# A change to a kernel

A Trainium2 kernel in raw Bass for eight cores. Each change is traced through the code before it is run; then its result is given, and at the end why.

## The reference

~~~python
import numpy as np
import jax
import jax.numpy as jnp
def _softmax(x, axis=-1):
    return jax.nn.softmax(x, axis=axis)
def _gelu(x):
    return jax.nn.gelu(x, approximate=True)
def _silu(x):
    return jax.nn.silu(x)
def _sigmoid(x):
    return jax.nn.sigmoid(x)
def _layernorm(x, axis=-1, eps=1e-05):
    m = jnp.mean(x, axis=axis, keepdims=True)
    v = jnp.var(x, axis=axis, keepdims=True)
    return (x - m) / jnp.sqrt(v + eps)
def _scatter_add(tgt, idx, src, axis=0):
    return tgt.at[idx].add(src)
def _segment_sum(src, seg, n):
    return jax.ops.segment_sum(src, seg, n)
kernel_name = 'mk_recurrent_d1_jaxref_r4_aa565d'
def setup_inputs(seed: int=0):
    np.random.seed(seed)
    _w = jnp.asarray
    def _L0_attn_setup():
        import jax, jax.numpy as jnp
        import numpy as np
        DIM = 512
        N_HEADS = 32
        N_KV_HEADS = 8
        HEAD_DIM = DIM // N_HEADS
        ROPE_BASE = 10000.0
        BATCH = 2
        SEQ = 512
        def _rope_cos_sin(seq_len, dtype=jnp.float32):
            inv_freq = 1.0 / ROPE_BASE ** (jnp.arange(0, HEAD_DIM, 2, dtype=jnp.float32) / HEAD_DIM)
            pos = jnp.arange(seq_len, dtype=jnp.float32)
            freqs = pos[:, None] * inv_freq[None, :]
            return (jnp.cos(freqs).astype(dtype), jnp.sin(freqs).astype(dtype))
        def _apply_rope(x, cos, sin):
            cos = cos[None, None, :, :]
            sin = sin[None, None, :, :]
            x_even = x[..., ::2]
            x_odd = x[..., 1::2]
            rot_even = x_even * cos - x_odd * sin
            rot_odd = x_even * sin + x_odd * cos
            out = jnp.stack((rot_even, rot_odd), axis=-1)
            return out.reshape(x.shape)
        key = jax.random.key(seed)
        ks = jax.random.split(key, 5)
        s = 0.02
        return {'x': jax.random.normal(ks[0], (BATCH, SEQ, DIM), dtype=jnp.float32), 'wq': jax.random.normal(ks[1], (DIM, N_HEADS * HEAD_DIM), dtype=jnp.float32) * s, 'wk': jax.random.normal(ks[2], (DIM, N_KV_HEADS * HEAD_DIM), dtype=jnp.float32) * s, 'wv': jax.random.normal(ks[3], (DIM, N_KV_HEADS * HEAD_DIM), dtype=jnp.float32) * s, 'wo': jax.random.normal(ks[4], (DIM, DIM), dtype=jnp.float32) * s}
    _L0_attn_in = _L0_attn_setup()
    def _L0_ffn_setup():
        import jax, jax.numpy as jnp
        import numpy as np
        key = jax.random.key(seed)
        k1, k2, k3, k4 = jax.random.split(key, 4)
        B, S, D_IN, D_OUT = (4, 1024, 512, 512)
        x = jax.random.normal(k1, (B, S, D_IN), dtype=jnp.float32)
        weight = jax.random.normal(k2, (D_OUT, D_IN), dtype=jnp.float32) * 0.02
        scale_weight = jax.random.uniform(k3, (D_OUT,), dtype=jnp.float32, minval=0.5, maxval=1.5)
        bias = jax.random.normal(k4, (D_OUT,), dtype=jnp.float32) * 0.02
        return {'x': x, 'weight': weight, 'scale_weight': scale_weight, 'bias': bias}
    _L0_ffn_in = _L0_ffn_setup()
    _d = {'L0_attn_x': _L0_attn_in['x'], 'L0_attn_wq': _L0_attn_in['wq'], 'L0_attn_wk': _L0_attn_in['wk'], 'L0_attn_wv': _L0_attn_in['wv'], 'L0_attn_wo': _L0_attn_in['wo'], 'L0_ffn_weight': _L0_ffn_in['weight'], 'L0_ffn_scale_weight': _L0_ffn_in['scale_weight'], 'L0_ffn_bias': _L0_ffn_in['bias']}
    _x0 = _d['L0_attn_x']
    _d['L0_attn_x'] = jax.random.normal(jax.random.fold_in(jax.random.key(seed), 1), (8, 1024, 512), dtype=_x0.dtype)
    del _x0
    return _d
def reference(L0_attn_x, L0_attn_wq, L0_attn_wk, L0_attn_wv, L0_attn_wo, L0_ffn_weight, L0_ffn_scale_weight, L0_ffn_bias):
    def _L0_attn_ref(x, wq, wk, wv, wo):
        import jax, jax.numpy as jnp
        import numpy as np
        DIM = 512
        N_HEADS = 32
        N_KV_HEADS = 8
        HEAD_DIM = DIM // N_HEADS
        ROPE_BASE = 10000.0
        BATCH = 2
        SEQ = 512
        def _rope_cos_sin(seq_len, dtype=jnp.float32):
            inv_freq = 1.0 / ROPE_BASE ** (jnp.arange(0, HEAD_DIM, 2, dtype=jnp.float32) / HEAD_DIM)
            pos = jnp.arange(seq_len, dtype=jnp.float32)
            freqs = pos[:, None] * inv_freq[None, :]
            return (jnp.cos(freqs).astype(dtype), jnp.sin(freqs).astype(dtype))
        def _apply_rope(x, cos, sin):
            cos = cos[None, None, :, :]
            sin = sin[None, None, :, :]
            x_even = x[..., ::2]
            x_odd = x[..., 1::2]
            rot_even = x_even * cos - x_odd * sin
            rot_odd = x_even * sin + x_odd * cos
            out = jnp.stack((rot_even, rot_odd), axis=-1)
            return out.reshape(x.shape)
        b, s, _ = x.shape
        q = (x @ wq).reshape(b, s, N_HEADS, HEAD_DIM).transpose(0, 2, 1, 3)
        k = (x @ wk).reshape(b, s, N_KV_HEADS, HEAD_DIM).transpose(0, 2, 1, 3)
        v = (x @ wv).reshape(b, s, N_KV_HEADS, HEAD_DIM).transpose(0, 2, 1, 3)
        cos, sin = _rope_cos_sin(s, x.dtype)
        q = _apply_rope(q, cos, sin)
        k = _apply_rope(k, cos, sin)
        rep = N_HEADS // N_KV_HEADS
        if rep > 1:
            k = jnp.repeat(k, rep, axis=1)
            v = jnp.repeat(v, rep, axis=1)
        scores = jnp.einsum('bhqd,bhkd->bhqk', q, k) / HEAD_DIM ** 0.5
        causal = jnp.tril(jnp.ones((s, s), dtype=bool))
        scores = jnp.where(causal[None, None], scores, -jnp.inf)
        probs = jax.nn.softmax(scores, axis=-1)
        out = jnp.einsum('bhqk,bhkd->bhqd', probs, v)
        out = out.transpose(0, 2, 1, 3).reshape(b, s, DIM)
        return out @ wo
    def _L0_ffn_ref(x, weight, scale_weight, bias):
        import jax, jax.numpy as jnp
        import numpy as np
        w = weight * scale_weight[:, None]
        out = jnp.einsum('bsi,oi->bso', x, w) + bias
        return out
    x = L0_attn_x
    xn = _layernorm(x, axis=-1)
    s = _L0_attn_ref(xn, L0_attn_wq, L0_attn_wk, L0_attn_wv, L0_attn_wo)
    g = _silu(_L0_ffn_ref(xn, L0_ffn_weight, L0_ffn_scale_weight, L0_ffn_bias))
    x = x + s * g
    return x
_drawn_inputs = setup_inputs
def setup_inputs(seed=0):
    import zlib
    import numpy as np
    out = dict(_drawn_inputs(seed))
    spreads = {}
    factors = {'L0_attn_wq': 8.0,
     'L0_attn_wk': 8.0,
     'L0_attn_wv': 8.0,
     'L0_attn_wo': 8.0,
     'L0_ffn_weight': 8.0,
     'L0_ffn_scale_weight': 8.0,
     'L0_ffn_bias': 64.0}
    for name, (base, spread) in spreads.items():
        noise = np.random.default_rng([zlib.crc32(name.encode()), seed]).standard_normal(out[name].shape)
        drawn = base * np.exp(spread * noise) if base else spread * noise
        out[name] = jnp.asarray(drawn.astype(out[name].dtype))
    for name, factor in factors.items():
        out[name] = (out[name] * factor).astype(out[name].dtype)
    return out
~~~

## The kernel

This version passes the check below. Parts that the changes do not touch are left out, as marked.

~~~python
from contextlib import ExitStack
import concourse.bass as bass
from concourse import mybir
F32 = mybir.dt.float32
BF16 = mybir.dt.bfloat16
ALU = mybir.AluOpType
ACT = mybir.ActivationFunctionType
AX = mybir.AxisListType
CORES, S, D = 8, 1024, 512
P = 128
BANK = 512
HD = 16
KV, R = 8, 4
NC = D // P
NT = S // P
HALF = S // 2
HT = NT // 2
EPS = 1e-5
LOWEST = -3.0e38
# ... lines 20 to 25 stand in the diff
LAG = 2
ST_BANKS, BANKS = 3, 4
KROWS = P // 2
QUADS = [(s, kt) for s in range(STEPS) for kt in range(HT * (s // KV + 1))]
FIRST = [min(z for z, q in enumerate(QUADS) if q[0] == s) for s in range(STEPS)] + [len(QUADS)]
NZ = len(QUADS)
DIAGONAL = {z: n for n, z in enumerate(z for z, (s, kt) in enumerate(QUADS) if kt >= HT * (s // KV))}
def columns(z):
# ... lines 34 to 48 stand in the diff
M_LATER = 2
MUL_SLOT = 1
BT_SLOT = 4
REL_ACT = 0.33
# ... lines 53 to 68 stand in the diff
_k = [("C", ("K", 0), c) for c in range(2 * NC)]
PROLOGUE = ([("T", 0), ("T", 1)] + _k[:K_A] + [("T", 2)] + _k[K_A:K_B] + [("T", 3)] + _k[K_B:]
            + projection([("E", 0, 0), ("O", 0, 0), ("E", 0, 1), ("O", 0, 1)])
            + [("WT", 0), ("WT", 1)] + projection([("V", 0)]) + [("WT", 2), ("WT", 3)] + projection([("F", 0)])
            + woven(projection([("F", 1), ("F", 2)])[:A0_CHUNKS], a_units(0))
            + projection([("F", 1), ("F", 2), ("F", 3)])[A0_CHUNKS:M0_AT] + [("M", 0)]
            + woven(projection([("F", 1), ("F", 2), ("F", 3)])[M0_AT:], a_units(1)[:EARLY_A]))
FILL = [[] for _ in range(NZ)]
def spread(ops, first, last):
    for i, o in enumerate(ops):
        FILL[first + i * (last - first) // len(ops)].append(o)
# ... lines 80 to 88 left out
for t in range(HT, NT):
    FILL[0].append(("T", t))
spread(projection([("K", 1), ("E", 1, 0), ("O", 1, 0)]), K1_FIRST, Q_DONE)
spread(projection([("E", 1, 1), ("O", 1, 1), ("V", 1)] + [("F", t) for t in range(HT, NT)]), Q_DONE, FIRST[KV])
# ... lines 93 to 96 left out
       + [("C", ("WP", t), c) for t in range(HT + 2, WHOLE) for c in range(NC - 1)]
       + [("C", ("WF", WHOLE), c) for c in range(TAIL_FROM)], WP_FIRST, NZ)
A_LAST = FIRST[STEPS - 2] + 1
A_RATE = [RATE0] * 2 + [1.0] * (A_LAST - 2)
# ... lines 101 to 107 stand in the diff
        _z += 1
    A_SLOTS[_z].append(_o)
    A_END[_o[1]] = _z
    _done += _c
A_START = {s: min(z for z in range(NZ) if ("A", s, 0) in A_SLOTS[z]) for s in range(2, STEPS)}
O_SLOT = [FIRST[s + 1] - 1 + LAG for s in range(STEPS)]
SMALL, M_SLOT = {}, {}
for s in range(1, STEPS):
    assert A_END[s] + 3 <= FIRST[s], s
    M_SLOT[s] = A_END[s] + (M_LATER if A_END[s] + M_LATER + 3 <= FIRST[s] else 1)
    SMALL.setdefault(M_SLOT[s], []).append(("M", s))
# ... lines 119 to 125 stand in the diff
            done += took(o)
    placed += [(M_AT, o) for o in SMALL.get(z, [])]
    return [o for _, o in sorted(placed, key=lambda e: e[0])]
GROUPS = [(0, 2, NZ - 3), (2, HT, NZ - 1)]
GROUP_OF = {t: g for g, (a, b, _) in enumerate(GROUPS) for t in range(a, b)}
# ... lines 131 to 135 left out
A_READY = {piece: n for n, piece in enumerate([("BT", p) for p in range(KV - 1)]
                                              + [("BT", KV - 1, g) for g in range(len(GROUPS))])}
SLOTS = [slot_ops(z) for z in range(NZ)]
ORDER = PROLOGUE + [o for ops in SLOTS for o in ops] + TAIL
SA_AT = {o: n for n, o in enumerate(o for o in ORDER if o[0] in ("T", "WT", "A", "M") and o not in ACT_T)}
# ... lines 141 to 148 left out
def place_banks():
    now, vector, release = 0, 0, {}
    free, holds = [0] * (BANKS + ST_BANKS), [None] * (BANKS + ST_BANKS)
    cost = {"C": 850, "PV": 900, "ST": 200, "T": 250, "WT": 250, "M": 60}
    for z, ops in [(-1, PROLOGUE)] + list(enumerate(SLOTS)) + [(NZ, TAIL)]:
        inside = 0 <= z < NZ
        if z == FIRST[STEPS - 1] + LAG:
            b = min(range(BANKS), key=lambda i: free[i])
            BANK_OF["last sums"], BEFORE["last sums"], free[b] = b, holds[b], 2e9
# ... lines 158 to 164 stand in the diff
            if piece not in BANK_OF:
                b = min(range(BANKS + (ST_BANKS if o[:2] == ("A", 0) else 0)), key=lambda i: free[i])
                now = max(now, min(free[b], now + 600))
                BANK_OF[piece], BEFORE[piece], holds[b] = b, holds[b], piece
            b = BANK_OF[piece]
            if o[0] == "C":
                free[b] = 1e9 if inside or o[2] < LAST_CHUNK[piece] else now + 3500
                if inside and o[2] == LAST_CHUNK[piece]:
                    after = len(SLOTS[z + 1]) if z + 1 < NZ else 1
# ... lines 174 to 180 stand in the diff
ACT_SIDE, DVE_SIDE, POOL_SIDE, SP_SIDE = ({z: [] for z in range(NZ + 6)} for _ in range(4))
TILE_JOBS = {0: (("K", 0),), 3: (("K", 1),)}
for hf in range(2):
    for i in range(2):
# ... lines 185 to 187 left out
for m in (3, 4, 5):
    for job in TILE_JOBS[m]:
        ACT_SIDE[JOB_END[job] + 1].append(("EVAC", job))
# ... lines 191 to 213 left out
for kind, tiles in (("W", range(HT)), ("WP", range(HT, WHOLE))):
    for t in tiles:
        z = JOB_END[kind, t]
        DVE_SIDE[z + 1].append((kind, t))
        POOL_SIDE[z + 1].append((kind, t))
        if kind == "W":
            SP_SIDE[z + 3].append(("OUT", t))
for s in range(1, STEPS):
    DVE_SIDE[A_END[s]] += [("S", s, step) for step in range(4 + s // KV)]
    SP_SIDE[M_SLOT[s]].insert(0, ("MLOAD", s))
    if s >= QBUF:
        z = max(FIRST[s - QBUF + 1], STORE_SLOT[4 + (s % KV) // 4] + 1 if s >= KV else 0)
        assert z + 2 <= A_START[s]
# ... lines 227 to 233 stand in the diff
        def psum(name, shape):
            return ctx.enter_context(nc.psum_tensor(name, shape, F32))
        def sem(name):
            return ctx.enter_context(nc.semaphore(name))
        q_parts = nc.dram_tensor("q_parts", [2, 2, 3, 2, P, HALF], BF16, kind="Internal").ap()
        k_parts = nc.dram_tensor("k_parts", [2, 3, 2, KROWS, HALF], BF16, kind="Internal").ap()
        st = psum("st", [P, ST_BANKS, BANK])
        pp = psum("pp", [P, BANKS, BANK])
        o_ps = psum("o_ps", [P, BANK])
        q_stack = sb("q_stack", [P, QBUF, R * HALF], BF16)
        k_stack = sb("k_stack", [P, 2, KV, HALF], BF16)
        probs = sb("probs", [P, PBUF, R, BANK])
        w_qk = sb("w_qk", [P, NC, 5, P])
        w_v = sb("w_v", [P, NC, P])
        w_o = sb("w_o", [P, NC, D])
        w_f = sb("w_f", [P, NC, D])
# ... lines 250 to 256 stand in the diff
        x_t = sb("x_t", [P, NT, D])
        xn = sb("xn", [P, 2, D])
        stats = sb("stats", [P, NT, 6])
        mean_var = sb("mean_var", [P, NT, 2])
        rstd = sb("rstd", [P, NT])
        xn_T = sb("xn_T", [P, NC, HALF])
        ev = sb("ev", [P, 2, 2, HALF])
        turn = sb("turn", [P, 2, 2, HALF])
        parts = sb("parts", [P, 2, 3, 2, HALF], BF16)
        v_ones = sb("v_ones", [P, NT, KV, 2 * HD])
        mp = sb("mp", [P, 2, R, 8])
        m_rest = sb("m_rest", [P, R, HT])
        m_parts = sb("m_parts", [P, 3, R, HT], BF16)
        m_rows = sb("m_rows", [P, P], BF16)
        o_sb = sb("o_sb", [P, 2, HALF])
        r_sum = sb("r_sum", [P, HALF // 32])
        a_pair = sb("a_pair", [P, 2, HALF])
        a_T = sb("a_T", [P, NC, HALF])
        y_f = sb("y_f", [P, 2, D])
        gate = sb("gate", [P, NT, D])
# ... lines 277 to 279 left out
        raw_k = probs[:, 2, 0, :].rearrange("p (c n) -> p c n", c=NC)
        x_loaded = [sem(f"x_loaded{t}") for t in range(NT)]
        wk_loaded, wq_loaded, wv_loaded = sem("wk_loaded"), sem("wq_loaded"), sem("wv_loaded")
# ... lines 283 to 288 stand in the diff
        rstd_done = sem("rstd_done")
        normed = sem("normed")
        pj_full = sem("pj_full")
        act_read = sem("act_read")
        dve_read = sem("dve_read")
        turned = sem("turned")
        turned_copied = sem("turned_copied")
        roped = [sem(f"roped{m}") for m in range(6)]
        part_copied = [sem(f"part_copied{m}") for m in range(6)]
        split = [sem(f"split{m}") for m in range(6)]
        stored = [[sem(f"stored{m}_{c}") for c in range(3 if m in IN_PARTS else 1)] for m in range(6)]
        k_loaded = [sem(f"k_loaded{hf}") for hf in range(2)]
        q_loaded = [sem(f"q_loaded{i}") for i in range(QBUF)]
        m_loaded = [sem(f"m_loaded{i}") for i in range(QBUF)]
        sa_full = sem("sa_full")
        sa_free = sem("sa_free")
        m_step = sem("m_step")
        st_full = sem("st_full")
        exp_done = sem("exp_done")
        masked = sem("masked")
        pv_done = sem("pv_done")
        o_copied = sem("o_copied")
        o_turned = sem("o_turned")
        divided, last_divided = sem("divided"), sem("last_divided")
        a_ready = sem("a_ready")
        r_done = sem("r_done")
        y_done = sem("y_done")
        tanh_done = sem("tanh_done")
        first_gates, gate_done = sem("first_gates"), sem("gate_done")
        added, finished = sem("added"), sem("finished")
        out_stored = sem("out_stored")
        block = ctx.enter_context(nc.Block())
        def wait_read(eng, piece):
            if piece in SA_AT:
                eng.wait_ge(sa_free, SA_AT[piece] + 1)
            elif piece in TURNED:
                eng.wait_ge(turned_copied, TURNED[piece] + 1)
            elif piece in ACT_JOBS:
                eng.wait_ge(act_read, ACT_JOBS.index(piece) + 1)
            else:
                eng.wait_ge(dve_read, DVE_JOBS.index(piece) + 1)
        def bank_of(piece):
            b = BANK_OF[piece]
            return pp[:, b, :] if b < BANKS else st[:, b - BANKS, :]
# ... lines 333 to 336 left out
        def columns_of(op):
            first, last = GROUPS[op[2]][:2] if len(op) > 2 else (0, HT)
# ... lines 339 to 341 left out
        def divide_step(eng, queue, op, done):
# ... lines 343 to 348 left out
            queue.tensor_tensor(blocks(a_pair[:, pair % 2, :], cols)[:, :, side * HD:(side + 1) * HD],
                                blocks(o_t[:, n % 2, :], cols)[:, :, 0:HD],
                                r_sum[:, b, None].to_broadcast([P, b.stop - b.start, HD]), ALU.mult).then_inc(done, 1)
        def wait_turned(eng, piece):
            if piece in TURNED:
                eng.wait_ge(turned, TURNED[piece] + 1)
            else:
                eng.wait_ge(sa_full, SA_AT[piece] + 1)
# ... lines 357 to 362 left out
        def rope_step(eng, queue, m, step, mine):
# ... lines 364 to 376 left out
            else:
# ... lines 378 to 381 left out
                queue.tensor_tensor(ev[rows, b, 1, :], turn[rows, mine, 0, :], turn[rows, mine, 1, :],
                                    ALU.add).then_inc(roped[m], 1)
# ... lines 384 to 390 left out
        def _(sp):
            def side(name):
                kind, n = name[0], name[1]
                if kind == "STORE":
# ... lines 395 to 398 left out
                    if c.stop == 3:
                        sp.wait_ge(split[n], 2)
                    else:
                        sp.wait_ge(part_copied[n], c.stop)
                    sp.dma_start(dst[c].rearrange("c e p t -> p (c e) t"),
                                 parts[rows, n % 2, c].rearrange("p c e t -> p (c e) t")).then_inc(stored[n][c.start], 16)
                elif kind == "KLOAD":
                    src = k_parts[n].rearrange("c e (i h) t -> c (e i) (h t)", i=8)
                    first_row = (0, 3 * HD, 5 * HD)
                    for c in ((2, 1, 0) if len(name) == 2 else name[2]):
                        for done in stored[3 * n][:3 - c]:
                            sp.wait_ge(done, 16)
                        rows = slice(first_row[c], first_row[c] + HD * (3 - c))
                        sp.dma_start(k_stack[rows, n].rearrange("r h t -> r (h t)"),
                                     src[0:3 - c].rearrange("c r t -> r c t")).then_inc(k_loaded[n], 16)
                elif kind == "QLOAD":
                    hf, g = divmod(n, KV)
                    if n >= QBUF:
# ... lines 417 to 422 stand in the diff
                        rows = slice(first_row[c], first_row[c] + HD * (3 - c))
                        sp.dma_start(q_stack[rows, n % QBUF, :],
                                     src[c][:, None, :].to_broadcast([HD, 3 - c, R * HALF])).then_inc(
                                         q_loaded[n % QBUF], 16)
                elif kind == "MLOAD":
                    sp.wait_ge(sa_free, SA_AT["M", n] + 1)
                    for c in range(3):
# ... lines 430 to 435 stand in the diff
                    elif n in POOL_FINAL:
                        sp.wait_ge(added, WHOLE + 1 + POOL_FINAL.index(n))
                    else:
                        sp.wait_ge(finished, [t for t in range(HT, NT) if t not in POOL_FINAL].index(n) + 1)
                    sp.dma_start(out[n * P:(n + 1) * P, :], x_t[:, n, :]).then_inc(out_stored, 16)
            for t in range(2):
                sp.dma_start(x_t[:, t, :], x[t * P:(t + 1) * P, :]).then_inc(x_loaded[t], 16)
            sp.dma_start(raw_k, wk.rearrange("(c p) n -> p c n", p=P)).then_inc(wk_loaded, 16)
            for t in range(2, HT):
                sp.dma_start(x_t[:, t, :], x[t * P:(t + 1) * P, :]).then_inc(x_loaded[t], 16)
            sp.dma_start(raw_q, wq.rearrange("(c p) n -> p c n", p=P)).then_inc(wq_loaded, 16)
            sp.dma_start(cos_sin[0:KROWS, 1, :, :], rope_k[0]).then_inc(table_loaded[1], 16)
            sp.dma_start(cos_sin[:, 0, :, :], rope_q[0]).then_inc(table_loaded[0], 16)
            for t in range(HT, NT):
                sp.dma_start(x_t[:, t, :], x[t * P:(t + 1) * P, :]).then_inc(x_loaded[t], 16)
            with nc.allow_non_contiguous_dma(reason="512 scales, once"):
                sp.dma_start(scale_c[:, :], wscale.rearrange("(c p) -> p c", p=P)).then_inc(wf_loaded, 16)
            sp.dma_start(raw_f, wf.rearrange("(c p) n -> p c n", p=P)).then_inc(wf_loaded, 16)
            sp.dma_start(w_v[:, :, :], wv.rearrange("(c p) n -> p c n", p=P)).then_inc(wv_loaded, 16)
            sp.dma_start(bias_bc[:, :], wbias.rearrange("(a n) -> a n", a=1).to_broadcast([P, D])).then_inc(
                bias_loaded, 16)
            wo_rows = wo.rearrange("(c s h d) n -> s h d c n", c=NC, s=2, h=R)
# ... lines 458 to 467 stand in the diff
            sp.wait_ge(roped[1], 5)
            sp.wait_ge(roped[2], 5)
            sp.dma_start(cos_sin[:, 0, :, :], rope_q[1]).then_inc(table_loaded[0], 16)
# ... lines 471 to 475 left out
            sp.wait_ge(out_stored, 16 * NT)
        @block.tensor
        def _(pe):
            def strips(to, stationary, moving, start, stop):
                for j in range(0, P, 32):
                    mm = nc.tensor.matmul(to[j:j + 32, :], stationary[:, j:j + 32], moving, start=start, stop=stop)
                return mm
            def chunk(job, c):
# ... lines 484 to 498 left out
                if kind == "F":
                    pe.wait_ge(sa_free, SA_AT["WT", c] + 1)
                    mm = strips(pp[:, bank, :], xn_T[:, c, k % HT * P:(k % HT + 1) * P], w_f[:, c, :], start, stop)
                elif kind == "V":
                    if start:
                        pe.wait_ge(wv_loaded, 16)
                    for i in range(NC):
                        mm = strips(pp[:, bank, c * P:(c + 1) * P], xn_T[:, i, c * P:(c + 1) * P], w_v[:, i, :],
                                    i == 0, i == NC - 1)
                elif kind in "KEO":
# ... lines 509 to 511 left out
                    mm = strips(pp[:, bank, tokens], w_qk[:, c % NC, tile, :], xn_T[:, c % NC, tokens], start, stop)
                else:
                    pe.wait_ge(a_ready, 1 + A_READY[{"W": ("BT", c), "WP": ("BT", KV // 2 + c),
                                                     "WF": ("BT", KV // 2 + c) if c < NC - 1 else
                                                           ("BT", KV - 1, GROUP_OF[k % HT])}[kind]])
                    pe.wait_ge(wo_loaded, 16 * 2 * R)
                    mm = strips(pp[:, bank, :], a_T[:, c, k % HT * P:(k % HT + 1) * P], w_o[:, c, :], start, stop)
                if c == LAST_CHUNK[job]:
                    mm.then_inc(pj_full, 1)
            def small(op):
                kind, n = op[0], op[1]
                bank = BANK_OF[op]
                if BEFORE[op]:
# ... lines 525 to 538 stand in the diff
                    for j in range(0, 3 * R * HT, 32):
                        rows = slice(j, min(j + 32, 3 * R * HT))
                        mm = nc.tensor.matmul(pp[rows, bank, 0:P], turned_parts[:, rows], ident16[:, :],
                                              start=True, stop=True)
                    mm.then_inc(sa_full, 1)
                elif kind == "T":
                    pe.wait_ge(normed, n + 1)
                    for c in range(NC):
                        mm = nc.tensor.transpose(pp[:, bank, c * P:(c + 1) * P], xn[:, n % 2, c * P:(c + 1) * P],
                                                 ident[:, :])
                    mm.then_inc(turned if op in TURNED else sa_full, 1)
                else:
                    pe.wait_ge(wf_scaled, NC)
                    for c in range(NC):
                        mm = nc.tensor.transpose(pp[:, bank, c * P:(c + 1) * P], raw_f[:, c, n * P:(n + 1) * P],
                                                 ident[:, :])
                    mm.then_inc(sa_full, 1)
            def scores(z, h):
                s, kt = QUADS[z]
                first, n = columns(z)
                unit = R * z + h
                if z == FIRST[s] and h == 0:
                    pe.wait_ge(m_loaded[s % QBUF], 48 * (s // QBUF + 1))
                if unit >= ST_BANKS:
                    pe.wait_ge(exp_done, unit - ST_BANKS + 1)
                strips(st[:, unit % ST_BANKS, 0:n],
                       k_stack[0:ROWS, kt // HT, s % KV, kt % HT * P:(kt % HT + 1) * P],
                       q_stack[0:ROWS, s % QBUF, h * HALF + first:h * HALF + first + n], True, True).then_inc(st_full, 1)
            def weigh(z):
                s, kt = QUADS[z]
                first, n = columns(z)
                if z == FIRST[s]:
                    wait_read(pe, ("V", s // KV))
# ... lines 572 to 575 left out
                else:
                    pe.wait_ge(exp_done, R * (z + 1))
                if s == STEPS - 1:
                    if z == FIRST[s]:
                        wait_read(pe, BEFORE["last sums"])
                    for g, (a, b, last) in enumerate(GROUPS):
                        a, b = max(a * P, first), b * P
                        if a >= b:
                            continue
                        for h in range(R):
                            mm = nc.tensor.matmul(sums_of(g)[32 * h:32 * h + 32, a:b], v_ones[:, kt, s % KV, :],
                                                  probs[:, z % PBUF, h, a - first:b - first], start=(kt == 0),
                                                  stop=(z == last))
                else:
                    for h in range(R):
                        mm = nc.tensor.matmul(o_ps[32 * h:32 * h + 32, first:first + n], v_ones[:, kt, s % KV, :],
                                              probs[:, z % PBUF, h, 0:n], start=(kt == 0),
                                              stop=(z + 1 == FIRST[s + 1]))
                mm.then_inc(pv_done, 1)
            pe.wait_ge(consts, 4)
# ... lines 596 to 603 stand in the diff
                    weigh(op[1])
                elif op[0] == "C":
                    chunk(op[1], op[2])
                else:
                    small(op)
        @block.vector
        def _(dve):
            def taken(op):
                kind, n = op[0], op[1]
# ... lines 613 to 627 stand in the diff
                    dve.wait_ge(sa_full, before + 1)
                    nc.vector.tensor_copy(m_rows[0:3 * R * HT, :],
                                          got[0:3 * R * HT, 0:P]).then_inc(sa_free, 1)
                elif kind == "T":
                    dve.wait_ge(sa_full, before + 1)
                    nc.vector.tensor_copy(xn_T[:, :, n % HT * P:(n % HT + 1) * P],
                                          got.rearrange("p (c t) -> p c t", c=NC)).then_inc(sa_free, 1)
                else:
                    dve.wait_ge(sa_full, before + 1)
                    nc.vector.tensor_copy(w_f[:, n, :], got).then_inc(sa_free, 1)
            def side(name):
                kind, n = name[0], name[1]
                if kind == "LN":
# ... lines 641 to 643 left out
                    if len(name) == 2 or name[2] == 1:
# ... lines 645 to 647 left out
                        nc.vector.tensor_scalar(mean_var[:, n, 1:2], mean_var[:, n, 1:2], EPS, None,
                                                ALU.add).then_inc(ln_step, 1)
# ... lines 650 to 676 left out
                elif kind == "BT":
# ... lines 678 to 685 left out
                    nc.vector.transpose(a_T[:, n % (KV // 2), cols], a_pair[:, n % 2, cols]).then_inc(a_ready, 1)
                elif kind == "Y":
# ... lines 688 to 693 left out
                    nc.vector.tensor_tensor(y_f[:, n % 2, :], pp[:, bank, :], bias_bc[:, :],
                                            ALU.add).then_inc(dve_read, 1)
                elif kind == "G":
                    dve.wait_ge(tanh_done, n + 1)
                    nc.vector.scalar_tensor_tensor(out=gate[:, n, :], in0=gate[:, n, :], scalar=1.0,
                                                   in1=y_f[:, n % 2, :], op0=ALU.add, op1=ALU.mult).then_inc(gate_done, 1)
                else:
                    bank = BANK_OF[kind, n]
                    to = y_f[:, n % 2, :] if kind == "WP" else gate[:, n, :]
# ... lines 703 to 708 left out
            def split_maxima(s, step):
                m = mp[:, s % 2, :, 0:HT]
                last = SA_AT["A", s, len(UNITS[s]) - 1]
                if step == 0:
                    dve.wait_ge(sa_free, last + 1)
                    if s >= KV:
                        nc.vector.tensor_tensor(m, m, mp[:, s % 2, :, HT:2 * HT], ALU.max).then_inc(m_step, 1)
# ... lines 716 to 756 left out
                         + [("LN", 5), ("SPLIT", 1, 0), ("LN", 6), ("SPLIT", 1, 1)]):
                side(name)
            run([("WT", 0), ("WT", 1)], [])
            side(("LN", 7))
# ... lines 761 to 767 stand in the diff
                side(("S", 0, i))
            run([("M", 0)] + a_units(1)[:EARLY_A], [("Y", 2)])
            side(("Y", 3))
            left = []
            for z in range(NZ):
                first = [("NORM", 6), ("NORM", 7)] if z == 0 else []
                left = run(SLOTS[z], sorted(first + left + DVE_SIDE[z], key=lambda n: n[0] not in ("Y", "W", "WP")), True)
            for name in DVE_SIDE[NZ]:
                side(name)
            for g in range(len(GROUPS)):
                side(("DT", STEPS - 1, g))
                side(("R", STEPS - 1, g))
                divide_step(dve, nc.vector, ("MUL", STEPS - 1, g), last_divided)
                side(("BT", KV - 1, g))
            for t in range(HT, NT):
                side(("WF", t))
                if t not in POOL_FINAL:
# ... lines 785 to 787 left out
                    nc.vector.tensor_tensor(x_t[:, t, :], x_t[:, t, :], gate[:, t, :], ALU.add).then_inc(finished, 1)
        @block.scalar
        def _(act):
# ... lines 791 to 805 left out
            def side(name):
                kind, n = name[0], name[1]
                if kind == "EVAC":
                    job = n
# ... lines 810 to 816 stand in the diff
                                           act_read, 1)
                        return
                    m = 3 * job[1] if job[0] == "K" else 3 * job[1] + 1 + job[2]
# ... lines 820 to 867 left out
            for z in range(NZ):
                _, n = columns(z)
# ... lines 870 to 885 left out
        def _(pool):
# ... lines 887 to 890 left out
            def side(name):
# ... lines 892 to 898 left out
                elif kind == "G":
# ... lines 900 to 903 left out
                    nc.gpsimd.tensor_tensor(gate[:, n, :], gate[:, n, :], y_f[:, n % 2, :],
                                            ALU.add).then_inc(first_gates, 1)
                else:
# ... lines 907 to 910 left out
                    nc.gpsimd.tensor_tensor(x_t[:, n, :], x_t[:, n, :], part, ALU.add).then_inc(added, 1)
            nc.gpsimd.memset(minus_half[:, :], -0.5).then_inc(consts, 1)
            pool.wait_ge(consts, 1)
            nc.gpsimd.memset(ident[:, :], 0.0).then_inc(consts, 1)
            pool.wait_ge(consts, 2)
            nc.gpsimd.affine_select(out=ident[:, :], in_=ident[:, :], compare_op=ALU.not_equal, fill=1.0, base=0,
                                    pattern=[[-1, P]], channel_multiplier=1).then_inc(consts, 1)
            pool.wait_ge(consts, 3)
            nc.gpsimd.tensor_copy(ident16[:, :], ident[:, :]).then_inc(consts, 1)
# ... lines 920 to 934 stand in the diff
            for i in range(3):
                side(("ROPE", 2, i))
            for t in (6, 7):
# ... lines 938 to 942 left out
            for z in range(NZ):
                if z in DIAGONAL:
                    pool.wait_ge(exp_done, R * (z + 1))
                    nc.gpsimd.affine_select(out=probs[:, z % PBUF, :, 0:P], in_=probs[:, z % PBUF, :, 0:P],
                                            pattern=[[0, R], [1, P]], compare_op=ALU.is_ge, fill=0.0,
                                            base=0, channel_multiplier=-1).then_inc(masked, 1)
                for name in POOL_SIDE[z]:
# ... lines 950 to 955 stand in the diff
    import numpy as np
    inv = (1.0 / 10000.0 ** (np.arange(0, HD, 2, dtype=np.float32).astype(np.float64) / HD)).astype(np.float32)
    freqs = np.arange(S, dtype=np.float32)[None, :] * inv[:, None]
    both = np.stack([np.cos(freqs.astype(np.float64)), np.sin(freqs.astype(np.float64))], 1).astype(np.float32)
    both = np.repeat(both, copies, axis=0)
    return np.ascontiguousarray(np.stack([both[:, :, :HALF], both[:, :, HALF:]]))
def kernel(**inputs):
    import numpy as np
    import concourse.bacc as bacc
    from concourse.bass_utils import run_bass_kernel_spmd
    nc = bacc.Bacc("TRN2", target_bir_lowering=False, num_devices=1)
    x = np.ascontiguousarray(inputs["L0_attn_x"])
    args = [nc.dram_tensor("x", (S, D), F32, kind="ExternalInput").ap()]
# ... lines 969 to 974 stand in the diff
    build(nc, *args)
    maps = [dict(shared, x=np.ascontiguousarray(x[c])) for c in range(CORES)]
    r = run_bass_kernel_spmd(nc, maps, core_ids=list(range(CORES)))
    return np.stack([r.results[c]["out"] for c in range(CORES)])
~~~

## The check

Each version is built for the chip and then run in the instruction-level simulator with its race detector on. The run must end, and the outputs must be finite and agree with the reference within bounds. A version can fail by a data race, a semaphore race, a deadlock, NaN or inf, wrong values, a read of memory that it has not written, or a refusal by the build. The simulator fills memory that was never written with NaN and refuses most reads of bytes that still belong to an earlier tile. The race detector takes semaphore waits and drains, with what follows from them, as order. Queue order serves between TensorE's matmuls and transposes, except in the row-tile case below; on another engine it does not order a compute instruction's write after an earlier compute instruction's read, whatever the distance. It also counts as data races, when nothing orders them, two engines on one PSUM bank and 32-partition quadrant, reads included; two matmuls from different row tiles of one tiling mode into one bank and quadrant; and two Pool instructions in which different Q7 cores both read or both write the same 16 partitions, the cores being counted from each operand's start partition. A wait on an engine's compute instruction covers its earlier compute instructions. Most reads of SBUF or PSUM bytes last written under another tensor's name are refused, padding included.

## Change 1, to the kernel above

~~~diff
--- before.py
+++ after.py
@@ -20,6 +20,8 @@
 MASKED = -1.0e30
 DATA_ROWS = 96
 ROWS = 99
+STRIP = 32
+EDGE_PAIRS = (28, 30)
 STEPS = 2 * KV
 QBUF = 6
 PBUF = 3
@@ -34,15 +36,20 @@
     s, kt = QUADS[z]
     first = max(kt * P - s // KV * HALF, 0)
     return first, HALF - first
+def woven(a, b):
+    at = [((i + 0.5) / len(a), 0, o) for i, o in enumerate(a)] + [((i + 0.5) / len(b), 1, o) for i, o in enumerate(b)]
+    return [o for _, _, o in sorted(at, key=lambda e: e[:2])]
 def units(s):
     out = []
     for t in (0, 3, 1, 2):
-        for h in range(R):
-            if s >= KV:
-                out += [(h, t, 0, BANK, False), (h, t, BANK, (t + 1) * P, True)]
-            else:
-                out.append((h, t, 0, (t + 1) * P, True))
+        wide = (t + 1) * P
+        heads = BANK // wide
+        edges = [(h, heads, t, s // KV * HALF, wide, True) for h in range(0, R, heads)]
+        below = [(h, 1, t, 0, BANK, False) for h in range(R)] if s >= KV else []
+        out += woven(below, edges) if below else edges
     return out
+def columns_of_piece(piece):
+    return piece[1] * piece[4]
 UNITS = [units(s) for s in range(STEPS)]
 RATE0 = 0.85
 M_AT = 0.5
@@ -53,16 +60,13 @@
 REL_DVE = 0.9
 def projection(jobs):
     return [("C", job, c) for job in jobs for c in range(NC)]
-def woven(a, b):
-    at = [((i + 0.5) / len(a), 0, o) for i, o in enumerate(a)] + [((i + 0.5) / len(b), 1, o) for i, o in enumerate(b)]
-    return [o for _, _, o in sorted(at, key=lambda e: e[:2])]
 def a_units(s):
     return [("A", s, i) for i in range(len(UNITS[s]))]
 WARM = 30
 K_A = 1
 K_B = 2
-Y1_AT = 11
-EARLY_A = 8
+Y1_AT = 7
+EARLY_A = 6
 DVE_T = (2, 3)
 ACT_T = [("T", t) for t in range(NT) if t not in DVE_T]
 A0_CHUNKS, M0_AT = 6, 8
@@ -101,7 +105,7 @@
 A_SLOTS = [[] for _ in range(NZ)]
 A_END = {0: -1}
 _all = [o for s in range(1, STEPS) for o in a_units(s)][EARLY_A:]
-_cost = [UNITS[s][i][3] + 64 for _, s, i in _all]
+_cost = [columns_of_piece(UNITS[s][i]) + 64 for _, s, i in _all]
 _done, _z = 0, 0
 for _o, _c in zip(_all, _cost):
     while (_done + _c / 2) / sum(_cost) > sum(A_RATE[:_z + 1]) / sum(A_RATE):
@@ -119,7 +123,7 @@
 def slot_ops(z):
     long = FILL[z][:1] + ([("PV", z - LAG)] if z >= LAG else []) + FILL[z][1:]
     placed = [(h / R - 0.01, ("ST", z, h)) for h in range(R)]
-    for ops, took in ((long, lambda o: 1), (A_SLOTS[z], lambda o: UNITS[o[1]][o[2]][3] + 64)):
+    for ops, took in ((long, lambda o: 1), (A_SLOTS[z], lambda o: columns_of_piece(UNITS[o[1]][o[2]]) + 64)):
         total, done = sum(took(o) for o in ops), 0
         for o in ops:
             placed.append(((done + took(o) / 2) / total, o))
@@ -158,7 +162,7 @@
         for i, o in enumerate(ops):
             for b in release.get((z, i), []):
                 free[b] = now
-            now += UNITS[o[1]][o[2]][3] / 2.4 if o[0] == "A" else cost[o[0]]
+            now += columns_of_piece(UNITS[o[1]][o[2]]) / 2.4 if o[0] == "A" else cost[o[0]]
             if o[0] in ("ST", "PV"):
                 continue
             piece = o[1] if o[0] == "C" else o
@@ -174,7 +178,7 @@
                     at = int((REL_DVE if piece in DVE_JOBS else REL_ACT) * after)
                     release.setdefault((z + 1, at), []).append(b)
             else:
-                vector = max(vector, now) + (UNITS[o[1]][o[2]][3] if o[0] == "A" else 700)
+                vector = max(vector, now) + (columns_of_piece(UNITS[o[1]][o[2]]) if o[0] == "A" else 700)
                 free[b] = vector + 200
 place_banks()
 JOB_END = {o[1]: z for z, ops in enumerate(SLOTS) for o in ops if o[0] == "C"}
@@ -227,7 +231,7 @@
         SP_SIDE[z].append(("QLOAD", s))
 SPLITS = {s: 4 + s // KV for s in range(STEPS)}
 SPLIT_BASE = {s: sum(SPLITS[j] for j in range(s)) for s in range(STEPS)}
-def build(nc, x, wq, wk, wv, wo, wf, wscale, wbias, rope_q, rope_k, out):
+def build(nc, x, wq, wk, wv, wo, wf, wscale, wbias, rope_q, rope_k, edge_q, edge_k, out):
     with ExitStack() as ctx:
         def sb(name, shape, dt=F32):
             return ctx.enter_context(nc.sbuf_tensor(name, shape, dt))
@@ -250,7 +254,6 @@
         scale_c = sb("scale_c", [P, NC])
         bias_bc = sb("bias_bc", [P, D])
         cos_sin = sb("cos_sin", [P, 2, 2, HALF])
-        mask = sb("mask", [P, BANK])
         ident = sb("ident", [P, P])
         ident16 = sb("ident16", [P, P], BF16)
         minus_half = sb("minus_half", [P, 1])
@@ -283,6 +286,9 @@
         wf_loaded, wo_loaded, bias_loaded = sem("wf_loaded"), sem("wo_loaded"), sem("bias_loaded")
         table_loaded = [sem("table_q_loaded"), sem("table_k_loaded")]
         consts = sem("consts")
+        k_edge_loaded = [sem(f"k_edge_loaded{i}") for i in range(2)]
+        q_edge_loaded = [sem(f"q_edge_loaded{i}") for i in range(QBUF)]
+        q_cleared = [sem(f"q_cleared{i}") for i in range(QBUF)]
         w_placed = sem("w_placed")
         wf_scaled = sem("wf_scaled")
         ln_step = sem("ln_step")
@@ -417,6 +423,10 @@
                         sp.wait_ge(st_full, 4 * FIRST[n - QBUF + 1])
                     src = q_parts[hf, g // 4].rearrange("c e (i h) t -> c (e i) (h t)", i=8)[
                         :, :, g % 4 * R * HALF:(g % 4 + 1) * R * HALF]
+                    if n >= QBUF:
+                        sp.dma_start(q_stack[DATA_ROWS:ROWS, n % QBUF, :].rearrange("a (n b) -> a n b", b=BANK),
+                                     edge_q[0:ROWS - DATA_ROWS, None, :].to_broadcast(
+                                         [ROWS - DATA_ROWS, R, BANK])).then_inc(q_cleared[n % QBUF], 16)
                     m, first_row = 3 * hf + 1 + g // 4, (0, 3 * HD, 5 * HD)
                     for c in (range(3) if len(name) == 2 else name[2]):
                         sp.wait_ge(stored[m][c if m in IN_PARTS else 0], 16)
@@ -430,6 +440,16 @@
                         sp.dma_start(
                             q_stack[DATA_ROWS + c:DATA_ROWS + c + 1, n % QBUF, :].rearrange("a (n q) -> a n q", q=P),
                             m_rows[R * HT * c:R * HT * (c + 1), :]).then_inc(m_loaded[n % QBUF], 16)
+                elif kind == "KEDGE":
+                    heads = slice(0, 1) if n == 0 else slice(1, 2 * KV)
+                    count = heads.stop - heads.start
+                    sp.dma_start(k_stack[DATA_ROWS:P].rearrange("a n g t -> a (n g) t")[:, heads, :],
+                                 edge_k[:, None, :].to_broadcast([P - DATA_ROWS, count, HALF])).then_inc(
+                                     k_edge_loaded[n], 16)
+                elif kind == "QEDGE":
+                    sp.dma_start(q_stack[DATA_ROWS:P, n, :].rearrange("a (n b) -> a n b", b=BANK),
+                                 edge_q[:, None, :].to_broadcast([P - DATA_ROWS, R, BANK])).then_inc(
+                                     q_edge_loaded[n], 16)
                 elif kind == "OUT":
                     if n < HT:
                         sp.wait_ge(added, n + 1)
@@ -458,10 +478,12 @@
             for s in range(2):
                 for h in range(R):
                     sp.dma_start(w_o[(2 * h + s) * HD:(2 * h + s + 1) * HD, :, :], wo_rows[s, h]).then_inc(wo_loaded, 16)
-            for name in ([("STORE", 0, 0), ("STORE", 0, 1), ("KLOAD", 0, (2, 1)), ("STORE", 0, 2), ("STORE", 1, 0),
-                          ("KLOAD", 0, (0,)), ("STORE", 1, 1), ("QLOAD", 0, (0,)), ("STORE", 1, 2), ("QLOAD", 0, (1, 2))]
+            for name in ([("KEDGE", 0), ("QEDGE", 0), ("STORE", 0, 0), ("STORE", 0, 1), ("KLOAD", 0, (2, 1)), ("STORE", 0, 2), ("STORE", 1, 0),
+                          ("KLOAD", 0, (0,)), ("STORE", 1, 1), ("QLOAD", 0, (0,)), ("STORE", 1, 2), ("QLOAD", 0, (1, 2)),
+                          ("KEDGE", 1), ("QEDGE", 1)]
                          + [("QLOAD", s) for s in range(1, 4)]
-                         + [("MLOAD", 0), ("STORE", 2), ("QLOAD", 4), ("QLOAD", 5)]):
+                         + [("MLOAD", 0), ("QEDGE", 2), ("QEDGE", 3), ("STORE", 2), ("QEDGE", 4), ("QEDGE", 5),
+                            ("QLOAD", 4), ("QLOAD", 5)]):
                 side(name)
             sp.wait_ge(roped[0], 5)
             sp.dma_start(cos_sin[0:KROWS, 1, :, :], rope_k[1]).then_inc(table_loaded[1], 16)
@@ -525,14 +547,34 @@
                     wait_read(pe, BEFORE[op])
                 if kind == "A":
                     hf, g = divmod(n, KV)
-                    h, t, first, width, _ = UNITS[n][op[2]]
+                    h0, heads, t, first, width, edge = UNITS[n][op[2]]
                     if op[2] == 0:
                         for i in range(hf + 1):
                             pe.wait_ge(k_loaded[i], 48)
+                        pe.wait_ge(k_edge_loaded[0 if n == 0 else 1], 16)
                         pe.wait_ge(q_loaded[n % QBUF], 48 * (n // QBUF + 1))
-                    strips(bank_of(op)[:, 0:width],
-                           q_stack[0:DATA_ROWS, n % QBUF, h * HALF + t * P:h * HALF + (t + 1) * P],
-                           k_stack[0:DATA_ROWS, first // HALF, g, 0:width], True, True).then_inc(sa_full, 1)
+                        pe.wait_ge(q_edge_loaded[n % QBUF], 16)
+                        if n >= QBUF:
+                            pe.wait_ge(q_cleared[n % QBUF], 16 * (n // QBUF))
+                    for i in range(heads):
+                        to = bank_of(op)[:, i * width:(i + 1) * width]
+                        mine = slice((h0 + i) * HALF + t * P, (h0 + i) * HALF + (t + 1) * P)
+                        if not edge:
+                            mm = strips(to, q_stack[0:DATA_ROWS, n % QBUF, mine],
+                                        k_stack[0:DATA_ROWS, first // HALF, g, 0:width], True, True)
+                            continue
+                        for j in range(0, P, STRIP):
+                            own = width - P + j
+                            one = slice(mine.start + j, mine.start + j + STRIP)
+                            if own:
+                                nc.tensor.matmul(to[j:j + STRIP, 0:own], q_stack[0:DATA_ROWS, n % QBUF, one],
+                                                 k_stack[0:DATA_ROWS, first // HALF, g, 0:own], start=True, stop=True)
+                            times = (P - j) // STRIP
+                            mm = nc.tensor.matmul(
+                                to[j:j + STRIP, own:width], q_stack[:, n % QBUF, one],
+                                k_stack[:, first // HALF, g, None, own:own + STRIP].to_broadcast([P, times, STRIP]),
+                                start=True, stop=True)
+                    mm.then_inc(sa_full, 1)
                 elif kind == "M":
                     pe.wait_ge(m_step, SPLIT_BASE[n] + SPLITS[n])
                     turned_parts = m_parts.rearrange("p c h t -> p (c h t)")
@@ -596,8 +638,6 @@
             for op in ORDER:
                 for _ in range(WARM if op == ("T", 0) else 0):
                     nc.tensor.matmul(o_ps[:, 0:P], ident16[:, :], ident16[:, :], start=True, stop=True)
-                if op == ("ST", 0, 0):
-                    pe.wait_ge(consts, 8)
                 if op[0] == "ST":
                     scores(op[1], op[2])
                 elif op[0] == "PV":
@@ -613,15 +653,12 @@
                 before = SA_AT[op]
                 got = bank_of(op)
                 if kind == "A":
-                    h, t, _, width, edge = UNITS[n][op[2]]
+                    h, heads, t, _, width, edge = UNITS[n][op[2]]
                     dve.wait_ge(sa_full, before + 1)
-                    if edge:
-                        nc.vector.tensor_tensor_reduce(got[:, 0:width], got[:, 0:width], mask[:, BANK - width:BANK],
-                                                       1.0, LOWEST, ALU.add, ALU.max,
-                                                       mp[:, n % 2, h, t:t + 1]).then_inc(sa_free, 1)
-                    else:
-                        nc.vector.tensor_reduce(mp[:, n % 2, h, HT + t:HT + t + 1], got[:, 0:width], AX.X,
-                                                ALU.max).then_inc(sa_free, 1)
+                    column = t if edge else HT + t
+                    nc.vector.tensor_reduce(mp[:, n % 2, h:h + heads, column],
+                                            got[:, 0:heads * width].rearrange("p (h k) -> p h k", h=heads), AX.X,
+                                            ALU.max).then_inc(sa_free, 1)
                 elif kind == "M":
                     if n:
                         dve.wait_ge(m_loaded[(n - 1) % QBUF], 48 * ((n - 1) // QBUF + 1))
@@ -761,7 +798,6 @@
             run([("WT", 2), ("WT", 3)], [])
             for name in [("NORM", 4), ("NORM", 5)]:
                 side(name)
-            dve.wait_ge(consts, 8)
             run(a_units(0)[:Y1_AT], [("Y", 0)])
             run(a_units(0)[Y1_AT:], [("Y", 1)])
             for i in range(SPLITS[0]):
@@ -810,7 +846,7 @@
                     bank = BANK_OF[job]
                     if job[0] == "V":
                         if job[1] == 0:
-                            act.wait_ge(consts, 8)
+                            act.wait_ge(consts, 5)
                         wait_made(act, job)
                         nc.scalar.copy(v_ones[:, HT * job[1]:HT * (job[1] + 1), :, 0:HD],
                                        pp[:, bank, :].rearrange("p (t k d) -> p t k d", t=HT, k=KV)).then_inc(
@@ -920,15 +956,8 @@
             for t in range(HT):
                 power(t)
             pool.wait_ge(consts, 4)
-            nc.gpsimd.memset(mask[:, :], 0.0).then_inc(consts, 1)
+            nc.gpsimd.memset(v_ones[:, :, :, :].rearrange("p t k d -> p (t k d)"), 1.0).then_inc(consts, 1)
             pool.wait_ge(consts, 5)
-            nc.gpsimd.affine_select(out=mask[:, BANK - P:BANK], in_=mask[:, BANK - P:BANK], compare_op=ALU.is_ge,
-                                    fill=MASKED, base=0, pattern=[[-1, P]], channel_multiplier=1).then_inc(consts, 1)
-            pool.wait_ge(consts, 6)
-            nc.gpsimd.memset(v_ones[:, :, :, :].rearrange("p t k d -> p (t k d)"), 1.0).then_inc(consts, 1)
-            pool.wait_ge(consts, 7)
-            nc.gpsimd.memset(k_stack[DATA_ROWS:P, :, :, :], 1.0).then_inc(consts, 1)
-            pool.wait_ge(consts, 8)
             power(4)
             side(("SPLIT", 0, 1))
             power(5)
@@ -950,6 +979,20 @@
                     side(name)
             for name in POOL_SIDE[NZ] + [("WF", t) for t in POOL_FINAL]:
                 side(name)
+def edge_tables():
+    import numpy as np
+    q, k = np.zeros((P - DATA_ROWS, STRIP), np.float32), np.zeros((P - DATA_ROWS, STRIP), np.float32)
+    k[:ROWS - DATA_ROWS] = 1.0
+    row = ROWS - DATA_ROWS
+    for key in range(1, EDGE_PAIRS[0]):
+        k[row, key] = 1.0
+        q[row, :key] = -2.0 ** 100
+        row += 1
+    for key in EDGE_PAIRS:
+        k[row, key], k[row, key + 1] = 1.0, 2.0 ** 87
+        q[row, :key], q[row, key] = -2.0 ** 40, -2.0 ** -47
+        row += 1
+    return [np.ascontiguousarray(np.tile(a, (1, BANK // STRIP)).astype(mybir.dt.np(mybir.dt.bfloat16))) for a in (q, k)]
 _WEIGHTS = ["L0_attn_wq", "L0_attn_wk", "L0_attn_wv", "L0_attn_wo", "L0_ffn_weight", "L0_ffn_scale_weight",
             "L0_ffn_bias"]
 def rope_table(copies):
@@ -969,6 +1012,7 @@
     shared = {name: np.ascontiguousarray(inputs[name]) for name in _WEIGHTS}
     shared["rope_q"] = rope_table(P // (HD // 2))
     shared["rope_k"] = rope_table(KV)
+    shared["edge_q"], shared["edge_k"] = edge_tables()
     for name, a in shared.items():
         args.append(nc.dram_tensor(name, a.shape, mybir.dt.from_np(a.dtype), kind="ExternalInput").ap())
     args.append(nc.dram_tensor("out", (S, D), F32, kind="ExternalOutput").ap())
~~~

### Trace

1. Hunks, in order.
- Constants `STRIP = 32`, `EDGE_PAIRS`.
- `woven` moved up. `units` now gives (h, heads, t, first, width, edge), and `columns_of_piece` replaces the field-3 cost.
- `Y1_AT` 7, `EARLY_A` 6. Cost expressions in A_SLOTS, `slot_ops` and `place_banks` follow.
- `build` gains `edge_q`, `edge_k`; `mask` is gone; semaphores `k_edge_loaded`, `q_edge_loaded`, `q_cleared` are new.
- QLOAD clears q_stack rows 96:99 for n >= 6. KEDGE and QEDGE are new DMAs, placed in the SP list.
- PE "A": 128-row matmuls on the diagonal strip with a repeated moving operand; `consts` 8 wait removed.
- DVE "A": one `tensor_reduce`; `consts` 8 wait removed. ACT waits 5.
- Pool: mask and k_stack writes removed, v_ones memset now makes consts 5.
- Host: `edge_tables` and two more inputs.

2. Units. t=0: width 128, heads 4, one piece. t=3: width 512, four pieces. t=1: width 256, heads 2, two pieces. t=2: 512//384 = 1, four pieces. That is 11 for s<8 and 27 for s>=8. heads*width never exceeds 512, one bank. `Y1_AT` 7 and `EARLY_A` 6 lie inside 11. `woven` is defined before its first use at import.

3. Are all PSUM columns that DVE reads written? For strip j, the first matmul writes 0:own and the second own:width, with own = width-128+j. Width-own = 128-j = times*32. t=0, j=0: own 0, first matmul skipped, 4 repeats fill 128. t=1, j=64: own 192, repeats 2, fills 192:256. t=3, j=96: own 480, one repeat, ends at 512. Every head segment is complete. Each matmul has start and stop true, so clearing the bank's bits harms no sum. The K=96 and K=128 matmuls both start at row 0, and output partitions j:j+32 set the column tile, so no second row tile appears.

4. Is the maximum right? Queries t*128+j+i see keys 0:own unmasked and keys own:own+32 under the table. The repeats hold the same 32 keys, so later keys never enter. Table rows: 3 of ones, 27 for keys 1..27 (rows 3..29), rows 30 and 31 for the pairs: 32 in all. Key 5, query 4: -2^100; query 5: 0. Key 28: i<28 gives -2^40, i=28 gives -2^-47, harmless. Key 29: i<28 gives -2^127, finite in fp32; i=28 gives -2^40; i=29 gives 0. Key 31 likewise. No inf. Period 32 over 512 matches q offset h*512+t*128+j and key offset own, all multiples of 32.

5. Rows 96:99 must add nothing to A, yet carry the maxima for ST. edge_k has ones there and edge_q zeros. For n<6, QEDGE writes rows 96:128 and A waits `q_edge_loaded`; MLOAD writes 96:99 only after `sa_free` of M n, after A n was read. For n>=6 the clear follows `st_full >= 4*FIRST[n-QBUF+1]`, so the scores that read the old maxima are done and, through PE's `m_loaded` wait, so is the old MLOAD. A waits `q_cleared` 16*(n//6): 16 for n=6..11, 32 for 12..15. The clear for n=12 follows scores of 6, which follow PE's wait for 16, so the increments stay apart.

6. k_stack rows. Heads flatten to n*8+g; KEDGE 0 writes head 0, KEDGE 1 heads 1..15. A 0 waits the first, A n>=1 the second. ST 0 reads only head (0,0), ST 1 follows A 1, and A 8's half 1 is head 8, under the second. KLOAD stays within rows 0:96. The old Pool memset is gone, so there is no double writer. Reads at 96:128 are of bytes written under this name.

7. SP order, possible deadlock? KEDGE 0 and QEDGE 0 precede the first STORE. KEDGE 1 and QEDGE 1 precede MLOAD 0, which waits for M 0. PE issues M 0 before A 1 is complete and A 0 needs only what is already issued. QEDGE 2 and 3 follow MLOAD 0, and A 2 starts in slots after it. No circle is seen.

8. Removed waits. consts now counts 1..4, then v_ones at 5. ACT's V copy waits 5, and `weigh` waits on V's read, so the ones reach PE in order. DVE's consts 8 guarded mask, which is gone. PE's guarded k_stack's memset; step 6 replaces it. ST banks used by A 0 are still guarded through `m_loaded` before ST 0, since the maxima come after DVE's reads.

9. DVE reduce: input [P, heads, width] over X, output `mp[:, n % 2, h:h + heads, column]` of [P, heads]. One PSUM input, fp32 SBUF output: legal. All 16 (h, t) entries are written; below pieces fill HT+t.

10. Build assertions. Total cost is 7*5824-3456+8*15040 = 157632; with a rate sum near 80.7, A_END for s=1..7 comes to slots 1, 4, 7, 10, 13, 16, 19. `A_END[s] + 3 <= FIRST[s]` gives 4<=4, 7<=8, 10<=12 and so on. Spacing stays 3, so with M at most two slots after A_END no next SPLIT overtakes an M. s=8 ends at 26 of 32 and s=15 at 80 of 88.

11. A_START[8] moves from slot 20 to 19. `assert z + 2 <= A_START[s]` then needs STORE_SLOT[4] <= 16; that line is left out. FIRST[3]+2 = 14 is fine. For s=6 the start is 13 against 6, for s=12 it is 50 against 30.

12. New operands. The moving AP `[P, times, STRIP]` has a zero step in the middle, legal as a read pattern; the output is 2-D with the same element count. The Trainium skill does not say whether a builder compares those shapes. DMA sources that repeat are allowed (the skill's page "DMA: Bandwidth & Descriptors": a source may repeat). Argument order matches `shared` order: rope_q, rope_k, edge_q, edge_k. SBUF shrinks by the 2 KiB mask.

13. Weighing: no fault stands. The riskiest new access is the 128-row read of q_stack rows 96:99 for reused buffers, closed by `pe.wait_ge(q_cleared[n % QBUF], 16 * (n // QBUF))`. Residual risk lies in the unseen STORE_SLOT assertion and the moving operand's shape. The forecast is a pass.

Verdict before the run: it passes the check (chance of passing: 80 in 100).

### Result

The version passed the check.

## Why change 1 passed

A near version produced NaN or inf:

~~~text
NonfiniteError: st has 16684 nonfinite elements, 25.457763671875%
~~~

From that version to this one:

~~~diff
--- before.py
+++ after.py
@@ -21,6 +21,6 @@
 DATA_ROWS = 96
 ROWS = 99
-EDGE_KEYS = (5,) * 12 + (4,) * 17
-EDGE_STEP, EDGE_LOW, EDGE_HIGH = 55, -93, 72
+STRIP = 32
+EDGE_PAIRS = (28, 30)
 STEPS = 2 * KV
 QBUF = 6
@@ -560,11 +560,19 @@
                         to = bank_of(op)[:, i * width:(i + 1) * width]
                         mine = slice((h0 + i) * HALF + t * P, (h0 + i) * HALF + (t + 1) * P)
-                        below = width - P if edge else width
-                        if below:
-                            mm = strips(to[:, 0:below], q_stack[0:DATA_ROWS, n % QBUF, mine],
-                                        k_stack[0:DATA_ROWS, first // HALF, g, 0:below], True, True)
-                        if edge:
-                            mm = strips(to[:, below:width], q_stack[:, n % QBUF, mine],
-                                        k_stack[:, first // HALF, g, below:width], True, True)
+                        if not edge:
+                            mm = strips(to, q_stack[0:DATA_ROWS, n % QBUF, mine],
+                                        k_stack[0:DATA_ROWS, first // HALF, g, 0:width], True, True)
+                            continue
+                        for j in range(0, P, STRIP):
+                            own = width - P + j
+                            one = slice(mine.start + j, mine.start + j + STRIP)
+                            if own:
+                                nc.tensor.matmul(to[j:j + STRIP, 0:own], q_stack[0:DATA_ROWS, n % QBUF, one],
+                                                 k_stack[0:DATA_ROWS, first // HALF, g, 0:own], start=True, stop=True)
+                            times = (P - j) // STRIP
+                            mm = nc.tensor.matmul(
+                                to[j:j + STRIP, own:width], q_stack[:, n % QBUF, one],
+                                k_stack[:, first // HALF, g, None, own:own + STRIP].to_broadcast([P, times, STRIP]),
+                                start=True, stop=True)
                     mm.then_inc(sa_full, 1)
                 elif kind == "M":
@@ -974,14 +982,16 @@
 def edge_tables():
     import numpy as np
-    keys = np.arange(P)
-    last = np.cumsum(EDGE_KEYS)
-    q, k = np.zeros((P - DATA_ROWS, P), np.float32), np.zeros((P - DATA_ROWS, P), np.float32)
+    q, k = np.zeros((P - DATA_ROWS, STRIP), np.float32), np.zeros((P - DATA_ROWS, STRIP), np.float32)
     k[:ROWS - DATA_ROWS] = 1.0
-    for row, (n, end) in enumerate(zip(EDGE_KEYS, last), ROWS - DATA_ROWS):
-        first = end - n
-        k[row, first:end] = np.exp2(EDGE_LOW + EDGE_STEP * np.arange(n, dtype=np.float32))
-        before = np.minimum(keys - first, n - 1)
-        q[row] = np.where(before < n - 1, -np.exp2(EDGE_HIGH - EDGE_STEP * np.maximum(before, -1).astype(np.float32)), 0)
-    return [np.ascontiguousarray(np.tile(a, (1, BANK // P)).astype(mybir.dt.np(mybir.dt.bfloat16))) for a in (q, k)]
+    row = ROWS - DATA_ROWS
+    for key in range(1, EDGE_PAIRS[0]):
+        k[row, key] = 1.0
+        q[row, :key] = -2.0 ** 100
+        row += 1
+    for key in EDGE_PAIRS:
+        k[row, key], k[row, key + 1] = 1.0, 2.0 ** 87
+        q[row, :key], q[row, key] = -2.0 ** 40, -2.0 ** -47
+        row += 1
+    return [np.ascontiguousarray(np.tile(a, (1, BANK // STRIP)).astype(mybir.dt.np(mybir.dt.bfloat16))) for a in (q, k)]
 _WEIGHTS = ["L0_attn_wq", "L0_attn_wk", "L0_attn_wv", "L0_attn_wo", "L0_ffn_weight", "L0_ffn_scale_weight",
             "L0_ffn_bias"]
~~~

The place most easily broken is the size of the masked scores: the mask is now added inside the matmul, so every product must stay finite in fp32. In `edge_tables` the largest is `q[row, :key]` = -2^40 times `k[row, key + 1]` = 2^87, that is -2^127. For each query and key at most one edge row gives a nonzero product (the three rows of ones meet zeros in `edge_q`), so nothing adds to it but the ordinary score. The other masked values are -2^100 and -2^40. An unmasked key gets 0 or -2^-47.

The near version covered 128 keys with 29 rows. Its product is -2^(-21 + 55(i - b)), with i the key's place in its group and b the query's (-1 if earlier). From i - b = 3 it is -2^144, which is -inf. A five-key group starting at f has 3f + 3 such entries, a four-key group 2f + 1: 1026 + 3145 = 4171 per head, and four heads give 16684, the message's count out of 65536. So `st` very likely held the piece of step 0 with t=0.

`STRIP` matmuls with `to_broadcast([P, times, STRIP])` leave 31 thresholds for 29 rows, 27 single and two paired, so no row covers more than two keys and the four- and five-key exponent ladders are gone. The check names NaN or inf as a failure; the message shows that this covers the intermediate `st` in PSUM, and not only the outputs.

The trace in hindsight. The forecast was right. Step 4 decided it: it computed key 29's largest product as -2^127, "finite in fp32", where the near version's product of the same kind reaches -2^144 and more. Step 3 showed that every column DVE reads is written, and step 5 closed the reused rows 96:99 through `q_cleared`. The slot figures recount: 157632 in all, A_END 1 to 19 for steps 1 to 7, 26 and 80 later. Step 11 rested on the left-out `STORE_SLOT`, and step 12 left open the three-dimensional moving operand against a two-dimensional output. The pass settles both for the build and the simulator; a chip was not run. Step 13 named the reused rows as the riskiest access rather than the table's exponents, though step 4 had covered those.

To carry over. When a mask is moved into a matmul as extra contraction rows, multiply the stationary and moving values for every pair of query and key, the farthest masked pair included, and require each product and sum to stay below the fp32 limit.
